# Expert-block pipeline: waits thinned on ScalarE, VectorE and TensorE, and the VectorE order within a slot rearranged

A Trainium2 kernel in raw Bass, reviewed for correctness before it was run.

## The reference

~~~python
import numpy as np
import jax
import jax.numpy as jnp
def _softmax(x, axis=-1):
    return jax.nn.softmax(x, axis=axis)
def _gelu(x):
    return jax.nn.gelu(x, approximate=True)
def _silu(x):
    return jax.nn.silu(x)
def _sigmoid(x):
    return jax.nn.sigmoid(x)
def _layernorm(x, axis=-1, eps=1e-05):
    m = jnp.mean(x, axis=axis, keepdims=True)
    v = jnp.var(x, axis=axis, keepdims=True)
    return (x - m) / jnp.sqrt(v + eps)
def _scatter_add(tgt, idx, src, axis=0):
    return tgt.at[idx].add(src)
def _segment_sum(src, seg, n):
    return jax.ops.segment_sum(src, seg, n)
kernel_name = 'mk_sandwich_d1_jaxref_r8_e0248d'
def setup_inputs(seed: int=0):
    np.random.seed(seed)
    _w = jnp.asarray
    def _L0_attn_setup():
        import jax, jax.numpy as jnp
        import numpy as np
        B, T, C = (4, 512, 128)
        key = jax.random.key(seed)
        ks = jax.random.split(key, 6)
        s = 1.0 / np.sqrt(C)
        x = jax.random.normal(ks[0], (B, T, C), dtype=jnp.float32)
        Wi = jax.random.uniform(ks[1], (C, C), jnp.float32, -s, s)
        bi = jax.random.uniform(ks[2], (C,), jnp.float32, -s, s)
        Wr = jax.random.uniform(ks[3], (C, C), jnp.float32, -s, s)
        br = jax.random.uniform(ks[4], (C,), jnp.float32, -s, s)
        cap_lambda = jax.random.uniform(ks[5], (1,), jnp.float32, 0.9, 0.999)
        return {'x': x, 'Wi': Wi, 'bi': bi, 'Wr': Wr, 'br': br, 'cap_lambda': cap_lambda}
    _L0_attn_in = _L0_attn_setup()
    def _L0_ffn_setup():
        import jax, jax.numpy as jnp
        import numpy as np
        E = 32
        K = 4
        H = 128
        I = 96
        ROUTED_SCALING_FACTOR = 1.0
        key = jax.random.key(seed)
        k0, k1, k2, k3, k4, k5 = jax.random.split(key, 6)
        return {'hidden_states': jax.random.normal(k0, (1, 256, H), jnp.float32), 'gate_w': jax.random.normal(k1, (E, H), jnp.float32) * 0.02, 'w1': jax.random.normal(k2, (E, H, I), jnp.float32) * 0.02, 'w3': jax.random.normal(k3, (E, H, I), jnp.float32) * 0.02, 'w2': jax.random.normal(k4, (E, I, H), jnp.float32) * 0.02, 'e_bias': jax.random.normal(k5, (E,), jnp.float32) * 0.02}
    _L0_ffn_in = _L0_ffn_setup()
    _d = {'L0_attn_x': _L0_attn_in['x'], 'L0_attn_Wi': _L0_attn_in['Wi'], 'L0_attn_bi': _L0_attn_in['bi'], 'L0_attn_Wr': _L0_attn_in['Wr'], 'L0_attn_br': _L0_attn_in['br'], 'L0_attn_cap_lambda': _L0_attn_in['cap_lambda'], 'L0_ffn_gate_w': _L0_ffn_in['gate_w'], 'L0_ffn_w1': _L0_ffn_in['w1'], 'L0_ffn_w3': _L0_ffn_in['w3'], 'L0_ffn_w2': _L0_ffn_in['w2'], 'L0_ffn_e_bias': _L0_ffn_in['e_bias']}
    _x0 = _d['L0_attn_x']
    _d['L0_attn_x'] = jax.random.normal(jax.random.fold_in(jax.random.key(seed), 1), (16, 256, 128), dtype=_x0.dtype)
    del _x0
    return _d
def reference(L0_attn_x, L0_attn_Wi, L0_attn_bi, L0_attn_Wr, L0_attn_br, L0_attn_cap_lambda, L0_ffn_gate_w, L0_ffn_w1, L0_ffn_w3, L0_ffn_w2, L0_ffn_e_bias):
    def _L0_attn_ref(x, Wi, bi, Wr, br, cap_lambda):
        import jax, jax.numpy as jnp
        import numpy as np
        B, T, C = (4, 512, 128)
        it = jax.nn.sigmoid(jnp.einsum('btc,dc->btd', x, Wi) + bi)
        rt = jax.nn.sigmoid(jnp.einsum('btc,dc->btd', x, Wr) + br)
        at = jnp.exp(-8.0 * jax.nn.softplus(cap_lambda) * rt)
        gx = jnp.sqrt(1.0 - at ** 2) * (it * x)
        def step(h, inp):
            a, g = inp
            h = a * h + g
            return (h, h)
        _, ys = jax.lax.scan(step, jnp.zeros((x.shape[0], x.shape[2]), x.dtype), (jnp.swapaxes(at, 0, 1), jnp.swapaxes(gx, 0, 1)))
        return jnp.swapaxes(ys, 0, 1)
    def _L0_ffn_ref(hidden_states, gate_w, w1, w3, w2, e_bias):
        import jax, jax.numpy as jnp
        import numpy as np
        E = 32
        K = 4
        H = 128
        I = 96
        ROUTED_SCALING_FACTOR = 1.0
        orig_shape = hidden_states.shape
        x = hidden_states.reshape(-1, orig_shape[-1])
        T = x.shape[0]
        router_logits = x @ gate_w.T
        scores = jax.nn.sigmoid(router_logits.astype(jnp.float32))
        _, topk_ids = jax.lax.top_k(scores + e_bias[None, :], K)
        topk_w = jnp.take_along_axis(scores, topk_ids, axis=1)
        topk_w = topk_w / jnp.sum(topk_w, axis=1, keepdims=True)
        combine = jnp.zeros((T, E), jnp.float32).at[jnp.arange(T)[:, None], topk_ids].add(topk_w)
        g = jnp.einsum('th,ehi->tei', x, w1)
        u = jnp.einsum('th,ehi->tei', x, w3)
        a = jax.nn.silu(g) * u * combine[:, :, None].astype(x.dtype)
        out = jnp.einsum('tei,eih->th', a, w2)
        out = out * ROUTED_SCALING_FACTOR
        return out.reshape(orig_shape)
    x = L0_attn_x
    x = x + _layernorm(_L0_attn_ref(_layernorm(x, axis=-1), L0_attn_Wi, L0_attn_bi, L0_attn_Wr, L0_attn_br, L0_attn_cap_lambda), axis=-1)
    x = x + _layernorm(_L0_ffn_ref(_layernorm(x, axis=-1), L0_ffn_gate_w, L0_ffn_w1, L0_ffn_w3, L0_ffn_w2, L0_ffn_e_bias), axis=-1)
    return x
_drawn_inputs = setup_inputs
def setup_inputs(seed=0):
    import zlib
    import numpy as np
    out = dict(_drawn_inputs(seed))
    spreads = {}
    factors = {'L0_attn_br': 4.451}
    for name, (base, spread) in spreads.items():
        noise = np.random.default_rng([zlib.crc32(name.encode()), seed]).standard_normal(out[name].shape)
        drawn = base * np.exp(spread * noise) if base else spread * noise
        out[name] = jnp.asarray(drawn.astype(out[name].dtype))
    for name, factor in factors.items():
        out[name] = (out[name] * factor).astype(out[name].dtype)
    return out
~~~

## The kernel before

This version passed the check below.

Parts that the change does not touch are left out, as marked.

~~~python
from contextlib import ExitStack
import concourse.bass as bass
from concourse import mybir
ALU = mybir.AluOpType
ACT = mybir.ActivationFunctionType
AX_X, AX_XY = mybir.AxisListType.X, mybir.AxisListType.XY
F32 = mybir.dt.float32
BF16 = mybir.dt.bfloat16
F16 = mybir.dt.float16
U32 = mybir.dt.uint32
I32 = mybir.dt.int32
P = 128
EPS = 1e-5
K = 4
GT = 4
HALVES = 2
SLOTS = 4
DVE_TABLES = 17
def sandwich_kernel(nc: bass.Bass, x, Wi, bi, Wr, br, cap, gate_w, w1, w3, w2, e_bias, out, xs, ys):
    B, T, C = x.shape
    E, _, I = w1.shape
    TILES = B * T // P
    G = TILES // GT
    GH = G // HALVES
    TH = TILES // HALVES
    GC = GT * P
    SEQ = T
    REGION = TH * P + P
    MAX_BLOCKS = ys[0].shape[0] // P
# ... lines 30 to 32 left out
    with ExitStack() as ctx:
        def sb(name, shape, dt=F32):
            return ctx.enter_context(nc.sbuf_tensor(name, shape, dt))
        def sem(name):
            return ctx.enter_context(nc.semaphore(name))
        bank = [ctx.enter_context(nc.psum_tensor(f"bank{i}", [P, 512], F32)) for i in range(8)]
# ... lines 39 to 90 left out
        xbT_h, xbT_l = sb("xbT_h", [C, 2, 2, P], F16), sb("xbT_l", [C, 2, 2, P], F16)
        act_t, silu2, act_a = (sb(n, [P, 2, 2, I]) for n in ("act_t", "silu2", "act_a"))
        act_h, act_l = sb("act_h", [P, 2, 2, I], F16), sb("act_l", [P, 2, 2, I], F16)
        aT, yb = sb("aT", [I, 2, 2, 2, P], F16), sb("yb", [P, 2, 2, C])
# ... lines 95 to 124 left out
        s_ys = [[sem(f"s_ys{h}_{p}") for p in range(2)] for h in range(HALVES)]
        b_xT, b_xh, b_xl, b_gu, b_tanh, b_silu, b_act, b_ah, b_al, b_aT, b_aTc, b_y, b_yc = (
            [sem(f"{n}{h}") for h in range(HALVES)] for n in (
                "b_xT", "b_xh", "b_xl", "b_gu", "b_tanh", "b_silu", "b_act", "b_ah", "b_al", "b_aT", "b_aTc", "b_y", "b_yc"))
        v_wmax, pe_wmax, v_wrow, pe_wrow, v_wscale, a_wh, v_wl = (sem(n) for n in (
            "v_wmax", "pe_wmax", "v_wrow", "pe_wrow", "v_wscale", "a_wh", "v_wl"))
# ... lines 131 to 133 left out
        def ge(eng, s, n):
            if not isinstance(n, int) or n > 0:
                eng.wait_ge(s, n)
        def wait_apart(eng, s, n):
            if not isinstance(n, int):
                eng.to_reg(n)
            eng.wait_ge(s_const, 2)
# ... lines 141 to 256 left out
        def _(act):
# ... lines 258 to 304 left out
                act.activation(stdh[:], mvh[:, :, 1], ACT.Sqrt, bias=eps_c[:]).then_inc(a_stdh, 1)
            def std_second(g):
                act.wait_ge(v_var2, g + 1)
                act.activation(std2[:], mv2[:, :, 1], ACT.Sqrt, bias=eps_c[:]).then_inc(a_std2, 1)
            def norm_mixed(g):
                act.wait_ge(v_shifth, g + 1)
                ge(act, v_x1, g)
                norm(hn, lambda j: ps_h[:, j * P:(j + 1) * P], rstdh, shifth).then_inc(a_hn, 1)
            def norm_second(g):
                act.wait_ge(v_shift2, g + 1)
                ge(act, pe_x2T, g)
                ge(act, a_x2c, g)
                norm(xn2, lambda j: x_sb[:, bass.ds(g * GT + j, 1), :].rearrange("p a c -> p (a c)"),
                     rstd2, shift2).then_inc(a_xn2, 1)
            def copy_second(g):
                act.wait_ge(pe_x2T, g + 1)
                ge(act, pe_logit, g)
                act.copy(xn2T[:], ps_x2T[:]).then_inc(a_x2T, 1)
            def keep_second(g):
                act.wait_ge(a_xn2, g + 1)
                act.copy(xn2_all[:, bass.ds(g * GT, GT), :], xn2[:]).then_inc(a_x2c, 1)
            def scores(g):
                act.wait_ge(pe_logit, g + 1)
                ge(act, v_chosen, g)
                act.activation(th[:].rearrange("p j e -> p (j e)"), ps_logit[:, 0:GT * E], ACT.Tanh,
                               scale=0.5).then_inc(a_th, 1)
            def step(s, mix, nxt, old, sec, rt):
                if mix:
                    gates(s)
                if rt:
                    scores(s - 3)
                if mix:
                    retained(s)
                if nxt:
                    std_first(s + 1)
                if mix:
                    root(s)
                if old:
                    std_mixed(s - 1)
                if sec:
                    std_second(s - 2)
                if nxt:
                    norm_first(s + 1)
                if old:
                    norm_mixed(s - 1)
                if sec:
                    norm_second(s - 2)
                if nxt:
                    copy_first(s + 1)
                if sec:
                    copy_second(s - 2)
                    keep_second(s - 2)
            std_first(0)
            norm_first(0)
            copy_first(0)
            for s in range(4):
                step(s, True, True, s >= 1, s >= 2, s >= 3)
            with act.Fori(4, G - 1) as s:
                step(s, True, True, True, True, True)
            act.wait_ge(v_wscale, 1)
            for s in range(G - 1, G + 3):
                e = slice((s - G + 1) * E // 4, (s - G + 2) * E // 4)
                act.activation(w13_h[:, e, :, :], w13_raw[:, e, :, :], ACT.Identity, scale=wscale[:, 0:1])
                act.activation(w2_h[:, e, :], w2_raw[:, e, :], ACT.Identity, scale=wscale[0:I, 1:2]).then_inc(a_wh, 1)
                step(s, s < G, False, s <= G, s <= G + 1, True)
            for h in range(HALVES):
                most = steps_value(act, h)
                act.preload_act_table(ACT.Tanh)
                def slot(t, p, on):
                    o = 1 - p
                    if on[4]:
                        act.wait_ge(b_aT[h], t - 3)
                        if on[6]:
                            act.wait_ge(b_y[h], t - 5)
                        act.copy(aT[:, p, :, :, :].rearrange("i b f t -> i (b f t)"),
                                 ps_aT[p][0:I, :].bitcast(F16)[:, 0:4 * P]).then_inc(b_aTc[h], 1)
                    if on[0]:
                        act.wait_ge(b_xT[h], t + 1)
                        act.copy(xbT_h[:, p, :, :].rearrange("c b t -> c (b t)"), ps_xbT[p][:, 0:2 * P]).then_inc(b_xh[h], 1)
                    if on[5]:
                        act.wait_ge(b_yc[h], t - 4)
                        act.dma_start(ys[h][bass.ds((t - 5) * (2 * P), 2 * P), :].rearrange("(b p) c -> p b c", p=P),
                                      yb[:, o, :, :]).then_inc(s_ys[h][o], 16)
                    if on[1]:
                        act.wait_ge(b_gu[h], t)
                        act.activation(act_t[:, o, :, :], ps_gu[o][:, 0:4 * I].rearrange(
                            "t (b w i) -> t b w i", b=2, w=2)[:, :, 0, :], ACT.Tanh, scale=wscale[:, 2:3]).then_inc(b_tanh[h], 1)
                for t in range(6):
                    if h and t == 4:
                        wait_apart(act, b_y[h - 1], most_before * 2 + 6)
                    slot(t, t % 2, stages(t))
                most_before = most
                with act.Fori(1, most + 1) as q:
                    for p in range(2):
                        slot(q * 2 + 4 + p, p, stages())
                for t in range(5):
                    slot(most * 2 + 6 + t, t % 2, stages(left=t))
            for g in range(G):
                act.wait_ge(c_ve, g + 1)
                act.activation(std3[:, g % 2, :], mv3[:, g % 2, :, 1], ACT.Sqrt, bias=eps_c[:]).then_inc(c_std, 1)
        @block.vector
        def _(dve):
            def bn(source, st):
                for j in range(GT):
                    ins = dve.bn_stats(st[:, j, :], source(j))
                return ins
            def aggregate(st, mv):
                for j in range(GT):
                    ins = dve.bn_aggr(mv[:, j, :], st[:, j, :])
                return ins
            def x_tile(g):
                return lambda j: x_sb[:, bass.ds(g * GT + j, 1), :].rearrange("p a c -> p (a c)")
            def stats_first(g):
                wait_apart(dve, s_x, 16 * (g + 1))
                bn(x_tile(g), st1).then_inc(v_st1, 1)
            def var_first(g):
                wait_apart(dve, v_st1, g + 1)
                ge(dve, v_shift1, g)
                aggregate(st1, mv1).then_inc(v_var1, 1)
            def rstd(g, a_std, r, std, v_rstd):
                dve.wait_ge(a_std, g + 1)
                dve.reciprocal(r[:], std[:]).then_inc(v_rstd, 1)
            def shift(g, v_rstd, r, mv, out, v_shift):
                dve.wait_ge(v_rstd, g + 1)
                dve.scalar_tensor_tensor(out=out[:], in0=mv[:, :, 0], scalar=-1.0, in1=r[:],
                                         op0=ALU.mult, op1=ALU.mult).then_inc(v_shift, 1)
            def recur(g):
                dve.wait_ge(a_gate, g + 1)
                dve.scalar_tensor_tensor(out=gated[:], in0=ti[:], scalar=1.0, in1=xnT[:],
                                         op0=ALU.add, op1=ALU.mult).then_inc(v_gated, 1)
                dve.wait_ge(v_gated, g + 1)
                dve.tensor_tensor(gx[:], bq[:], gated[:], ALU.mult).then_inc(v_gx, 1)
            def scan(g):
                dve.wait_ge(v_gx, g + 1)
                ge(dve, pe_h, g)
                for t in range(0, GC, SEQ):
                    ins = dve.tensor_tensor_scan(hT[:, t:t + SEQ], at[:, t:t + SEQ], gx[:, t:t + SEQ], 0.0,
                                                 ALU.mult, ALU.add)
                ins.then_inc(v_scan, 1)
            def add_mixed(g):
                dve.wait_ge(a_hn, g + 1)
                dve.tensor_tensor(x_sb[:, bass.ds(g * GT, GT), :], x_sb[:, bass.ds(g * GT, GT), :], hn[:],
                                  ALU.add).then_inc(v_x1, 1)
            def choose(g):
                dve.wait_ge(a_th, g + 1)
                dve.scalar_tensor_tensor(out=biased[:], in0=th[:], scalar=0.5,
                                         in1=ebias_half[:].unsqueeze(1).to_broadcast([P, GT, E]),
                                         op0=ALU.mult, op1=ALU.add).then_inc(v_biased, 1)
            def best(g):
                wait_apart(dve, v_biased, g + 1)
# ... lines 455 to 473 left out
            def weights_chosen(g):
                dve.tensor_tensor(chosen[:], hot_all[:, bass.ds(g * GT, GT), :, :],
                                  th[:].unsqueeze(2).to_broadcast([P, GT, K, E]), ALU.mult).then_inc(v_chosen, 1)
            def count(g, reset=0):
                dve.wait_ge(v_mask, g + 1)
# ... lines 479 to 487 left out
            def rows(g):
                dve.wait_ge(v_pos, g + 1)
                dve.tensor_tensor(picked[:], hot_all[:, bass.ds(g * GT, GT), :, :],
                                  pos[:].unsqueeze(2).to_broadcast([P, GT, K, E]), ALU.mult).then_inc(v_picked, 1)
                dve.wait_ge(v_wsel, g + 1)
                dve.tensor_scalar(wscore[:], wsel[:], 0.5, 0.5, ALU.mult, ALU.add).then_inc(v_wscore, 1)
                wait_apart(dve, v_picked, g + 1)
                group = row_f[:, bass.ds(g * GT, GT), :]
# ... lines 496 to 503 left out
            def step(s, mix, nxt, old, sec, rt, between=None, before=None):
# ... lines 505 to 549 left out
                if rt:
# ... lines 551 to 553 left out
                    dve.tensor_tensor(wt_all[:, bass.ds((s - 3) * GT, GT), :], wscore[:],
                                      winv[:].unsqueeze(2).to_broadcast([P, GT, K]), ALU.mult).then_inc(v_wt, 1)
                if mix:
                    recur(s)
                if mix:
                    scan(s)
            def tables(h):
# ... lines 561 to 572 left out
                link(dve.tensor_copy(nblk[:], nblk_i[:]))
                link(dve.tensor_tensor_scan(cum[:], ones_e[:], nblk[:], 0.0, ALU.mult, ALU.add))
                link(dve.tensor_scalar(past[:], cum[:], iota_p[:], None, ALU.is_le))
                link(dve.tensor_tensor(past_n[:], past[:], nblk[:], ALU.mult))
                link(dve.tensor_reduce(tcol[:, 0:1], past[:], AX_X, ALU.add))
                link(dve.tensor_reduce(tcol[:, 1:2], past_n[:], AX_X, ALU.add))
                link(dve.tensor_scalar(tcol[:, 2:3], tcol[:, 0:1], float(E - 1), None, ALU.min))
                link(dve.tensor_tensor(tcol[:, 3:4], iota_p[:], tcol[:, 1:2], ALU.subtract))
                link(dve.tensor_scalar(tcol[:, 4:5], tcol[:, 3:4], float(P), None, ALU.mult))
                link(dve.scalar_tensor_tensor(out=tcol[:, 5:6], in0=tcol[:, 0:1], scalar=float(REGION), in1=tcol[:, 4:5],
                                              op0=ALU.mult, op1=ALU.add))
                dve.tensor_tensor(past_n[:], cnt[:], region_e[:], ALU.add).then_inc(v_tcol, 1)
                link(dve.tensor_scalar(steps_u[:, 0:1], cum[0:1, E - 1:E], -1.0 - 2.0 * SLOTS, None, ALU.add))
# ... lines 586 to 593 left out
                dve.scalar_tensor_tensor(out=pack[h][:], in0=past[:], scalar=float(P), in1=region_e[:],
                                         op0=ALU.mult, op1=ALU.subtract).then_inc(v_shift, 1)
            def result_rows(groups):
                for g in groups:
# ... lines 598 to 602 left out
                    dve.tensor_tensor(shifts[:], hot_all[:, g * GT:(g + 1) * GT, :, :],
                                      pack[h][:].unsqueeze(1).unsqueeze(1).to_broadcast([P, GT, K, E]),
                                      ALU.mult).then_inc(l_pack, 1)
                    dve.wait_ge(l_pack, n + 1)
                    dve.tensor_reduce(shift_f[:], shifts[:], AX_X, ALU.add).then_inc(l_pack, 1)
                    dve.wait_ge(l_pack, n + 2)
                    dve.tensor_tensor(row_ys[:, g * GT * K:(g + 1) * GT * K].rearrange("p (j k) -> p j k", j=GT),
                                      row_f[:, g * GT:(g + 1) * GT, :], shift_f[:], ALU.add).then_inc(v_pack, 1)
            def weights_max(part):
                dve.wait_ge(s_wexp[part], 16)
                raw = w13_raw[:, :, part, :] if part < 2 else w2_raw
                dve.tensor_reduce(wmax[0:raw.shape[0], part:part + 1], raw, AX_XY, ALU.max,
                                  apply_absolute_value=True).then_inc(v_wmax, 1)
            def weights_scale():
                n = [0]
                def link(ins):
                    n[0] += 1
                    ins.then_inc(v_wrow, 1)
                    dve.wait_ge(v_wrow, n[0])
                dve.wait_ge(pe_wmax, 1)
                link(dve.tensor_reduce(wtop3[:], ps_setup[0:1, 0:3 * P].rearrange("a (w p) -> a w p", w=3), AX_X, ALU.max))
                link(dve.tensor_scalar(wtop[:], wtop3[:, 1:3], 2.0 ** -60, None, ALU.max))
                link(dve.tensor_tensor(wtop[:, 0:1], wtop[:, 0:1], wtop3[:, 0:1], ALU.max))
                link(dve.tensor_scalar(wpow[:].bitcast(U32), wtop[:].bitcast(U32), 0x7F800000, None, ALU.bitwise_and))
                link(dve.tensor_scalar(wrow[:, 4:6], wpow[:], 2.0, None, ALU.mult))
                link(dve.reciprocal(wrow[:, 0:2], wrow[:, 4:6]))
                link(dve.tensor_copy(wrow[:, 2:3], wpow[:, 0:1]))
                link(dve.tensor_tensor(wrow[:, 6:7], wrow[:, 4:5], wrow[:, 4:5], ALU.mult))
                link(dve.tensor_tensor(wrow[:, 3:4], wrow[:, 6:7], wpow[:, 1:2], ALU.mult))
            def weights_rest(quarter):
                dve.wait_ge(a_wh, quarter + 1)
                e = slice(quarter * E // 4, (quarter + 1) * E // 4)
                dve.scalar_tensor_tensor(out=w13_l[:, e, :, :], in0=w13_raw[:, e, :, :], scalar=wscale[:, 0:1],
                                         in1=w13_h[:, e, :, :], op0=ALU.mult, op1=ALU.subtract)
                dve.scalar_tensor_tensor(out=w2_l[:, e, :], in0=w2_raw[:, e, :], scalar=wscale[0:I, 1:2],
                                         in1=w2_h[:, e, :], op0=ALU.mult, op1=ALU.subtract).then_inc(v_wl, 1)
            stats_first(0)
            var_first(0)
            dve.wait_ge(s_small, 64)
            dve.memset(decay[:, 4:5], 0.25)
            dve.wait_ge(s_decay, 1)
            dve.scalar_tensor_tensor(out=decay[:, 5:6], in0=decay[:, 0:1], scalar=0.0, in1=decay[:, 3:4],
                                     op0=ALU.max, op1=ALU.add).then_inc(l_tab, 1)
            dve.wait_ge(l_tab, 1)
            dve.tensor_scalar(decay[:, 5:6], decay[:, 5:6], -4.0, None, ALU.mult).then_inc(s_decay, 1)
            dve.wait_ge(s_setT, 1)
            dve.tensor_copy(wiT[:], ps_setup[:, 0:P])
            dve.tensor_copy(wrT[:], ps_setup[:, P:2 * P])
            dve.tensor_copy(gateT[:], ps_setup[:, 2 * P:2 * P + E]).then_inc(s_wT, 1)
            dve.wait_ge(s_const, 2)
            dve.tensor_copy(ident_h[:], ident[:]).then_inc(s_wT, 1)
            dve.tensor_scalar(ebias_half[:], ebias[:], 0.5, None, ALU.add).then_inc(v_ebias, 1)
            dve.wait_ge(v_ebias, 1)
            rstd(0, a_std1, rstd1, std1, v_rstd1)
            shift(0, v_rstd1, rstd1, mv1, shift1, v_shift1)
            for s in range(4):
                step(s, True, True, s >= 1, s >= 2, s >= 3,
                     between=[None, lambda: weights_max(0), lambda: (weights_max(1), weights_max(2)), weights_scale][s])
            with dve.Fori(4, GH + 3) as s:
                step(s, True, True, True, True, True)
            dve.wait_ge(pe_wrow, 1)
            dve.tensor_copy(wscale[:, 0:4], ps_setup[:, 0:4]).then_inc(v_wscale, 1)
            for s in range(GH + 3, G + 3):
                step(s, s < G, s + 1 < G, s <= G, s <= G + 1, True, between=lambda: weights_rest(s - G + 1),
                     before=[lambda: tables(0), None, lambda: result_rows((0, 1)), lambda: result_rows((2, 3))][s - G + 1])
            tables(1)
            for h in range(HALVES):
                most = steps_value(dve, h)
                if h:
                    result_rows(range(GH, G))
                def slot(t, q, p, on):
                    gu = ps_gu[p][:, 0:4 * I].rearrange("t (b w i) -> t b w i", b=2, w=2)
                    if on[2]:
                        dve.wait_ge(b_tanh[h], t - 1)
                        dve.scalar_tensor_tensor(out=silu2[:, p, :, :], in0=act_t[:, p, :, :], scalar=1.0,
                                                 in1=gu[:, :, 0, :], op0=ALU.add, op1=ALU.mult).then_inc(b_silu[h], 1)
                    if on[0]:
                        dve.wait_ge(b_xh[h], t + 1)
                        dve.tensor_tensor(xbT_l[:, p, :, :].rearrange("c b t -> c (b t)"), ps_xbT[p][:, 0:2 * P],
                                          xbT_h[:, p, :, :].rearrange("c b t -> c (b t)"), ALU.subtract).then_inc(b_xl[h], 1)
                    if on[2]:
                        dve.wait_ge(b_silu[h], t - 1)
                        if on[4]:
                            dve.wait_ge(b_al[h], t - 3)
                        dve.tensor_tensor(act_a[:, p, :, :], silu2[:, p, :, :], gu[:, :, 1, :], ALU.mult).then_inc(b_act[h], 1)
                    if on[2]:
                        dve.wait_ge(b_act[h], t - 1)
                        if on[4]:
                            dve.wait_ge(b_aT[h], t - 3)
                        dve.tensor_copy(act_h[:, p, :, :], act_a[:, p, :, :]).then_inc(b_ah[h], 1)
                        dve.wait_ge(b_ah[h], t - 1)
                        dve.tensor_tensor(act_l[:, p, :, :], act_a[:, p, :, :], act_h[:, p, :, :], ALU.subtract).then_inc(b_al[h], 1)
                    if on[4]:
                        dve.wait_ge(b_y[h], t - 3)
                        if on[6]:
                            dve.wait_ge(s_ys[h][p], q * 16)
                        dve.tensor_copy(yb[:, p, :, :].rearrange("t b c -> t (b c)"), ps_y[p][:, 0:2 * P]).then_inc(b_yc[h], 1)
                for t in range(6):
                    if h and t == 4:
                        for p in range(2):
                            wait_apart(dve, s_ys[0][p], most_before * 16 + 48)
                    slot(t, t // 2 - 2, t % 2, stages(t))
                most_before = most
                with dve.Fori(1, most + 1) as q:
                    for p in range(2):
                        slot(q * 2 + 4 + p, q, p, stages())
                for t in range(4):
                    slot(most * 2 + 6 + t, most + 1 + t // 2, t % 2, stages(left=t))
            def combine(g, h):
                b = g % 2
                n = [g * (K + 1)]
                def link(ins):
                    n[0] += 1
                    ins.then_inc(l_mix, 1)
                    wait_apart(dve, l_mix, n[0])
                if g >= 2:
                    dve.wait_ge(c_fin, g - 1)
                if g < G - 1:
                    dve.wait_ge(s_yk[g], 16 * GT * K)
                for k in range(K):
                    if g == G - 1:
                        dve.wait_ge(s_last[k], 16 * GT)
                    for j in range(GT):
                        t = g * GT + j
                        y = yk[h][:, t - h * TH, k, :]
                        if k == 0:
                            ins = dve.tensor_scalar(mix[:, b, j, :], y, wt_all[:, t, 0:1], None, ALU.mult)
                        else:
                            ins = dve.scalar_tensor_tensor(out=mix[:, b, j, :], in0=y, scalar=wt_all[:, t, k:k + 1],
                                                           in1=mix[:, b, j, :], op0=ALU.mult, op1=ALU.add)
                    link(ins)
                link(bn(lambda j: mix[:, b, j, :], st3))
                aggregate(st3, mv3[:, b, :, :]).then_inc(c_ve, 1)
                assert n[0] == (g + 1) * (K + 1)
            def finish(g):
                b = g % 2
                dve.wait_ge(c_std, g + 1)
                dve.reciprocal(rstd3[:, b, :], std3[:, b, :]).then_inc(c_rstd, 1)
                dve.wait_ge(c_rstd, g + 1)
                for j in range(GT):
                    dve.tensor_scalar(mix[:, b, j, :], mix[:, b, j, :], mv3[:, b, j, 0:1], rstd3[:, b, j:j + 1],
                                      ALU.subtract, ALU.mult).then_inc(s_fin, 1)
                dve.wait_ge(s_fin, GT * (g + 1))
                dve.tensor_tensor(x_sb[:, g * GT:(g + 1) * GT, :], mix[:, b, :, :], x_sb[:, g * GT:(g + 1) * GT, :],
                                  ALU.add).then_inc(c_fin, 1)
            dve.tensor_scalar(wt_all[:], wt_all[:], wscale[:, 3:4], None, ALU.mult).then_inc(v_wt, 1)
            dve.wait_ge(v_wt, G + 1)
            for g in range(G):
                combine(g, g // GH)
                if g:
                    finish(g - 1)
            finish(G - 1)
        @block.tensor
        def _(pe):
            pe.wait_ge(s_const, 2)
            pe.wait_ge(s_wmix, 48)
            pe.transpose(ps_setup[:, 0:P], wi_raw[:], ident[:])
            pe.transpose(ps_setup[:, P:2 * P], wr_raw[:], ident[:])
            pe.transpose(ps_setup[:, 2 * P:2 * P + E], gate_raw[:], ident[0:E, 0:E]).then_inc(s_setT, 1)
            def turn_first(g):
# ... lines 763 to 778 left out
                pe.wait_ge(a_xn2, g + 1)
                ge(pe, a_x2T, g)
                for j in range(GT):
                    ins = pe.transpose(ps_x2T[:, j * P:(j + 1) * P], xn2[:, j, :], ident[:])
                ins.then_inc(pe_x2T, 1)
            def router(g):
                pe.wait_ge(a_x2T, g + 1)
                ge(pe, a_th, g)
                for j in range(GT):
                    ins = pe.matmul(ps_logit[:, j * E:(j + 1) * E], xn2T[:, j * P:(j + 1) * P], gateT[:],
                                    start=True, stop=True)
                ins.then_inc(pe_logit, 1)
            def positions(g, reset):
                pe.wait_ge(v_mask, g + 1)
                ge(pe, v_seen, g + reset)
                for j in range(GT):
                    dst = ps_pos[:, j * E:(j + 1) * E]
                    pe.matmul(dst, ones[:], seen[:], start=True, stop=False)
                    for i in range(j):
                        pe.matmul(dst, ones[:], mask[:, i, :], start=False, stop=False)
                    ins = pe.matmul(dst, before[:], mask[:, j, :], start=False, stop=True)
                ins.then_inc(pe_pos, 1)
            def tables(h):
                pe.wait_ge(v_seen, (h + 1) * GH + h)
                pe.matmul(ps_pos[:, 128:128 + E], ones[:], seen[:], start=True, stop=True).then_inc(pe_cnt, 1)
                pe.wait_ge(v_tcol, h + 1)
                pe.transpose(ps_setup[0:1, 0:P], tcol[:, 2:3], ident[:])
                pe.transpose(ps_setup[0:1, P:2 * P], tcol[:, 5:6], ident[:]).then_inc(pe_tab, 1)
            def step(s, mix, nxt, sec, rt, reset=0):
                if rt:
                    positions(s - 3, reset)
                if nxt:
                    turn_first(s + 1)
                if sec:
                    turn_second(s - 2)
                if mix:
                    mixed(s)
                if nxt:
                    mixer(s + 1)
                if sec:
                    router(s - 2)
            turn_first(0)
            pe.wait_ge(s_wT, 2)
            mixer(0)
            for s in range(4):
                step(s, True, True, s >= 2, s >= 3)
                if s == 2:
                    pe.wait_ge(v_wmax, 3)
                    for part in range(3):
                        ins = pe.transpose(ps_setup[0:1, part * P:(part + 1) * P], wmax[:, part:part + 1], ident[:])
                    ins.then_inc(pe_wmax, 1)
            pe.wait_ge(v_wrow, 9)
            pe.matmul(ps_setup[:, 0:4], ones_row[:], wrow[:, 0:4], start=True, stop=True).then_inc(pe_wrow, 1)
            with pe.Fori(4, GH + 3) as s:
                step(s, True, True, True, True)
            tables(0)
            for s in range(GH + 3, G + 3):
                step(s, s < G, s + 1 < G, s < G + 2, True, 1)
            tables(1)
            pe.wait_ge(v_wl, 4)
            experts = rows_loader(pe, "expert", 10, (0, 1, 2, 3, 6, 7, 8, 9))
            for h in range(HALVES):
                most = steps_value(pe, h)
                def slot(t, q, p, on, e_gu, e_y):
                    o = 1 - p
                    if on[0]:
                        for b in range(2):
                            pe.wait_ge(s_xb[h][2 * p + b], q * 16 + 48)
                            ins = pe.transpose(ps_xbT[p][:, b * P:(b + 1) * P], xb[:, 2 * p + b, :], ident[:])
                        ins.then_inc(b_xT[h], 1)
                    if on[1]:
                        pe.wait_ge(b_xl[h], t)
                        if on[3]:
                            pe.wait_ge(b_act[h], t - 2)
                        for b in range(2):
                            dst = ps_gu[o][:, b * 2 * I:(b + 1) * 2 * I]
                            w_h, w_l = (w13[:, bass.ds(e_gu[b], 1), f, :, :].rearrange("c a w i -> c (a w i)") for f in range(2))
                            pe.matmul(dst, xbT_h[:, o, b, :], w_h, start=True, stop=False)
                            pe.matmul(dst, xbT_h[:, o, b, :], w_l, start=False, stop=False)
                            ins = pe.matmul(dst, xbT_l[:, o, b, :], w_h, start=False, stop=True)
                        ins.then_inc(b_gu[h], 1)
                    if on[4]:
                        pe.wait_ge(b_aTc[h], t - 3)
                        if on[6]:
                            pe.wait_ge(b_yc[h], t - 5)
                        for b in range(2):
                            dst = ps_y[p][:, b * P:(b + 1) * P]
                            w_h, w_l = (w2s[:, bass.ds(e_y[b], 1), f, :].rearrange("i a c -> i (a c)") for f in range(2))
                            pe.matmul(dst, aT[:, p, b, 0, :], w_h, start=True, stop=False)
                            pe.matmul(dst, aT[:, p, b, 0, :], w_l, start=False, stop=False)
                            ins = pe.matmul(dst, aT[:, p, b, 1, :], w_h, start=False, stop=True)
                        ins.then_inc(b_y[h], 1)
                    if on[3]:
                        pe.wait_ge(b_al[h], t - 2)
                        aT16 = ps_aT[o][0:I, :].bitcast(F16)
                        for b in range(2):
                            for f, part in enumerate((act_h, act_l)):
                                at16 = (2 * b + f) * P
                                ins = pe.transpose(aT16[:, at16:at16 + P], part[:, o, b, :], ident_h[:])
                        ins.then_inc(b_aT[h], 1)
                def step(t, q, on0, on1):
                    if isinstance(q, int) and q == -2:
                        e = [None] * 6 + experts(expert_of[h], 0, E - 1)[0:2]
                    elif isinstance(q, int) and q == -1:
                        e = [None] * 4 + experts(expert_of[h], 2, E - 1)[0:4]
                    else:
                        e = experts(expert_of[h], q * SLOTS, E - 1)
                    e_y, e_gu = e[0:4], e[4:8]
                    slot(t, q, 0, on0, e_gu[0:2], e_y[0:2])
                    slot(t + 1, q, 1, on1, e_gu[2:4], e_y[2:4])
                for t in (0, 2, 4):
                    if h and t == 4:
                        wait_apart(pe, b_yc[h - 1], most_before * 2 + 6)
                    step(t, t // 2 - 2, stages(t), stages(t + 1))
                most_before = most
                with pe.Fori(1, most + 1) as q:
                    step(q * 2 + 4, q, stages(), stages())
                for t in (0, 2):
                    step(most * 2 + 6 + t, most + 1 + t // 2, stages(left=t), stages(left=t + 1))
_INS = ["L0_attn_x", "L0_attn_Wi", "L0_attn_bi", "L0_attn_Wr", "L0_attn_br", "L0_attn_cap_lambda",
        "L0_ffn_gate_w", "L0_ffn_w1", "L0_ffn_w3", "L0_ffn_w2", "L0_ffn_e_bias"]
def kernel(**inputs):
    import numpy as _np
    import concourse.bacc as _bacc
    from concourse import mybir as _mybir
    from concourse.bass_utils import run_bass_kernel_spmd as _run
    nc = _bacc.Bacc("TRN2", target_bir_lowering=False, num_devices=1)
    arrays, args = {}, []
    for name in _INS:
        a = _np.ascontiguousarray(inputs[name])
        arrays[f"in_{name}_dram"] = a
        args.append(nc.dram_tensor(f"in_{name}_dram", a.shape, _mybir.dt.from_np(a.dtype), kind="ExternalInput").ap())
    shape = inputs["L0_attn_x"].shape
    experts = inputs["L0_ffn_gate_w"].shape[0]
    fp32 = _mybir.dt.float32
    args.append(nc.dram_tensor("out_0_dram", shape, fp32, kind="ExternalOutput").ap())
    tokens = shape[0] * shape[1] // HALVES
    blocks = -(-(tokens * K // P + experts - 1) // SLOTS) * SLOTS
    for kind, rows in (("xs", (experts + 1) * (tokens + P)), ("ys", blocks * P)):
        args.append([nc.dram_tensor(f"{kind}{h}_dram", (rows, shape[2]), fp32, kind="Internal").ap() for h in range(HALVES)])
    sandwich_kernel(nc, *args)
    r = _run(nc, [arrays], core_ids=[0])
    return r.results[0]["out_0_dram"]
~~~

## The change

The change cuts semaphore waits from the software pipeline that runs the routed experts. Within a slot, VectorE now finishes both reads of the gate/up PSUM bank before it produces the low half of the next transposed block. The existing `b_xl` wait on TensorE then also covers the bank's reuse. Three other reuse waits are dropped, or kept only for the drain slots, because a wait already present is meant to imply them.

~~~diff
--- before.py
+++ after.py
@@ -373,10 +373,8 @@
                 def slot(t, p, on):
                     o = 1 - p
                     if on[4]:
                         act.wait_ge(b_aT[h], t - 3)
-                        if on[6]:
-                            act.wait_ge(b_y[h], t - 5)
                         act.copy(aT[:, p, :, :, :].rearrange("i b f t -> i (b f t)"),
                                  ps_aT[p][0:I, :].bitcast(F16)[:, 0:4 * P]).then_inc(b_aTc[h], 1)
                     if on[0]:
                         act.wait_ge(b_xT[h], t + 1)
@@ -675,20 +673,20 @@
                     if on[2]:
                         dve.wait_ge(b_tanh[h], t - 1)
                         dve.scalar_tensor_tensor(out=silu2[:, p, :, :], in0=act_t[:, p, :, :], scalar=1.0,
                                                  in1=gu[:, :, 0, :], op0=ALU.add, op1=ALU.mult).then_inc(b_silu[h], 1)
+                    if on[2]:
+                        dve.wait_ge(b_silu[h], t - 1)
+                        if on[4]:
+                            dve.wait_ge(b_al[h], t - 3)
+                        dve.tensor_tensor(act_a[:, p, :, :], silu2[:, p, :, :], gu[:, :, 1, :], ALU.mult).then_inc(b_act[h], 1)
                     if on[0]:
                         dve.wait_ge(b_xh[h], t + 1)
                         dve.tensor_tensor(xbT_l[:, p, :, :].rearrange("c b t -> c (b t)"), ps_xbT[p][:, 0:2 * P],
                                           xbT_h[:, p, :, :].rearrange("c b t -> c (b t)"), ALU.subtract).then_inc(b_xl[h], 1)
                     if on[2]:
-                        dve.wait_ge(b_silu[h], t - 1)
-                        if on[4]:
-                            dve.wait_ge(b_al[h], t - 3)
-                        dve.tensor_tensor(act_a[:, p, :, :], silu2[:, p, :, :], gu[:, :, 1, :], ALU.mult).then_inc(b_act[h], 1)
-                    if on[2]:
                         dve.wait_ge(b_act[h], t - 1)
-                        if on[4]:
+                        if not on[0]:
                             dve.wait_ge(b_aT[h], t - 3)
                         dve.tensor_copy(act_h[:, p, :, :], act_a[:, p, :, :]).then_inc(b_ah[h], 1)
                         dve.wait_ge(b_ah[h], t - 1)
                         dve.tensor_tensor(act_l[:, p, :, :], act_a[:, p, :, :], act_h[:, p, :, :], ALU.subtract).then_inc(b_al[h], 1)
@@ -847,10 +845,8 @@
                             ins = pe.transpose(ps_xbT[p][:, b * P:(b + 1) * P], xb[:, 2 * p + b, :], ident[:])
                         ins.then_inc(b_xT[h], 1)
                     if on[1]:
                         pe.wait_ge(b_xl[h], t)
-                        if on[3]:
-                            pe.wait_ge(b_act[h], t - 2)
                         for b in range(2):
                             dst = ps_gu[o][:, b * 2 * I:(b + 1) * 2 * I]
                             w_h, w_l = (w13[:, bass.ds(e_gu[b], 1), f, :, :].rearrange("c a w i -> c (a w i)") for f in range(2))
                             pe.matmul(dst, xbT_h[:, o, b, :], w_h, start=True, stop=False)
@@ -858,10 +854,8 @@
                             ins = pe.matmul(dst, xbT_l[:, o, b, :], w_h, start=False, stop=True)
                         ins.then_inc(b_gu[h], 1)
                     if on[4]:
                         pe.wait_ge(b_aTc[h], t - 3)
-                        if on[6]:
-                            pe.wait_ge(b_yc[h], t - 5)
                         for b in range(2):
                             dst = ps_y[p][:, b * P:(b + 1) * P]
                             w_h, w_l = (w2s[:, bass.ds(e_y[b], 1), f, :].rearrange("i a c -> i (a c)") for f in range(2))
                             pe.matmul(dst, aT[:, p, b, 0, :], w_h, start=True, stop=False)
~~~

## The check

The check is the build for the chip, then a run in the instruction-level simulator with its race detector on. The run must end, and the outputs must be finite and agree with the reference within bounds. The ways it can end:

A. it passes
B. a data race: two accesses to the same memory (SBUF, PSUM or DRAM) that nothing orders, a PSUM bank conflict among them
C. a semaphore race: a wait that different increments can meet, or an increment or clear that is not ordered with a wait and can change what the wait sees
D. deadlock or hang: instructions wait on each other for ever, whether the build finds the cycle, the simulator stops, or the run times out
E. NaN or inf turns up in an output or on the way
F. wrong values: finite, but they differ from the reference by more than the check allows
G. a read of memory that was never written or still holds another tile's data, or an access out of bounds
H. the build refuses the kernel: no space, an operand or instruction that the hardware rules do not allow, or a check of the builder such as low-precision accumulation
I. the chip stops the program with an error

## The review, before the run

Notation: slot t, p = t%2, o = 1-p. Stage i handles item t-i, and N = `most*2+6` items run per half. The body of `stages` is not shown. Its uses fit "item t-i exists": t >= i while filling, all true in `Fori`, left < i while draining.

**Gate/up bank, PE wait on `b_act` removed.** Slot t writes item t-1 into `ps_gu[o]`, last used by item t-3. Its readers are ACT's tanh and DVE's `silu2` and `act_a`, the DVE pair in DVE slot t-1. DVE order there is now `silu2`(t-3), `act_a`(t-3), `xbT_l`(t-1). PE still has `pe.wait_ge(b_xl[h], t)`, met only by that `xbT_l`, so both DVE reads are over. The tanh read precedes them through `b_tanh`. At t=3, `b_xl` >= 3 comes from DVE slot 2, after `act_a`(0). In the old order `xbT_l` came before `act_a`, so the removal depends on the move, and the move is made.

**`act_t` reuse.** ACT overwrites item t-3's buffer after `b_gu` >= t. That follows `b_xl` >= t and therefore `silu2`(t-3).

**`aT`, ACT wait on `b_y` removed.** ACT overwrites `aT[p]` for item t-4; PE read it for item t-6 in PE slot t-2. ACT waits for `b_aT` >= t-3, raised by the transposes of item t-4 in PE slot t-1. PE emits on[4] before on[3], so the y matmuls of items t-6 and t-5 come earlier. The Trainium skill's TensorE page says matmuls finish in program order.

**`ps_y`, PE wait on `b_yc` removed.** This place deserves the least trust. PE writes item t-4; DVE's `yb` copy read item t-6 in DVE slot t-2, raising `b_yc` to t-5.
- Steady state: `b_xl` >= t comes from DVE slot t-1, which is later.
- Drain slots N+1 to N+3 have no on[1], and `act_l` precedes the `yb` copy, so `b_al` does not help either.
- What remains is `b_aTc` >= t-3 from ACT slot t. In slot t-1 ACT ran `act.wait_ge(b_yc[h], t - 4)`, which is t-5 in this slot's terms, ahead of its store.
- For N+1: ACT slot N waits for N-4, which is item N-5, the one needed. N+2 and N+3 need N-3 and N-2, and ACT slots N+1 and N+2 wait for exactly those.
- The wait stands before a DMA issue, but in the same ACT instruction stream as the later copy.

**`act_h`/`act_l`, `b_aT` wait now under `if not on[0]`.** DVE overwrites item t-4, read by the PE transposes in slot t-1. With on[0], DVE has just passed `b_xh` >= t+1. ACT raises that after its on[4] block, which waits for `b_aT` >= t-3. At t=4 that is `b_aT` >= 1, as needed. At t=2 and 3 there is no earlier item in this half. Draining slots N and N+1 take the explicit wait, with the old value.

**Same-engine hazards.** `silu2` to `act_a` keeps `b_silu`. `act_a` to `act_h` keeps `b_act`, and `act_h` to `act_l` keeps `b_ah`. `act_a` over its previous contents keeps `b_al` >= t-3, which also covers `act_l`'s read of the old `act_h`.

**In-order completion as evidence.** The passing version already signals only the last of several instructions, for example the `wiT`, `wrT`, `gateT` copies with one `s_wT`, the `w13_h`/`w2_h` pair with one `a_wh`, and each matmul group. It also uses transitive ordering: `xbT_l` reuse goes through `b_tanh`.

**Half boundary.** The on[6] waits never fired for t < 6. The explicit t == 4 waits on `b_y[h-1]`, `b_yc[h-1]` and `s_ys[0][p]` remain. DVE's drain ends after `b_y` = N, covering `act_h` and `act_l`.

**Counts and deadlock.** No increment was added or removed. `act_a` moves ahead of a cross-engine wait and needs only DVE's own signals plus the already awaited tanh, so no new cycle appears.

**Banks, values, shapes.** The two parities of `ps_gu` and of `ps_y` are indexed separately and the slices are unchanged. Arithmetic, dtypes and operands are identical.

Chances: A 92%, B 5%, C 1%, D 1%, E 0%, F 1%, G 0%, H 0%, I 0%.

Forecast: A

## The result

The version passed the check.

## An earlier try

An earlier version of this change failed with a data race:

~~~text
RaceCondition: Single-core race (core 0)
WRITE(act_h) without proper synchronization with prior op READ(act_h) which is PE instruction #944, but this WRITE is only synchronized with PE instructions through #943.
Prior Instruction I-4347 :  PE Matmult wait:S[b_al0]>=R[PE_tmp_4344] out=[dt.float16@bank4_set:[[1024, 96], [1, 128]]] in=[dt.float16@ident_h_set:[[128, 128], [1, 128]], dt.float16@act_h_set:[[384, 128], [1, 96]]] start_tensor_calc=True stop_tensor_calc=True is_transpose=True tile_size=(128, 128) tile_position=(0, 0) 
Current Instruction I-2953 : DVE TensorCopy wait:S[b_act0]>=R[DVE_tmp_2943] out=[dt.float16@act_h_set:[[384, 128], [1, 192]]] in=[dt.float32@act_a_set:[[384, 128], [1, 192]]]  update:S[b_ah0]++1
~~~

From that version to this one:

~~~diff
--- before.py
+++ after.py
@@ -679,18 +679,20 @@
                         if on[4]:
                             dve.wait_ge(b_al[h], t - 3)
                         dve.tensor_tensor(act_a[:, p, :, :], silu2[:, p, :, :], gu[:, :, 1, :], ALU.mult).then_inc(b_act[h], 1)
                     if on[0]:
                         dve.wait_ge(b_xh[h], t + 1)
                         dve.tensor_tensor(xbT_l[:, p, :, :].rearrange("c b t -> c (b t)"), ps_xbT[p][:, 0:2 * P],
                                           xbT_h[:, p, :, :].rearrange("c b t -> c (b t)"), ALU.subtract).then_inc(b_xl[h], 1)
                     if on[2]:
                         dve.wait_ge(b_act[h], t - 1)
+                        if not on[0]:
+                            dve.wait_ge(b_aT[h], t - 3)
                         dve.tensor_copy(act_h[:, p, :, :], act_a[:, p, :, :]).then_inc(b_ah[h], 1)
                         dve.wait_ge(b_ah[h], t - 1)
                         dve.tensor_tensor(act_l[:, p, :, :], act_a[:, p, :, :], act_h[:, p, :, :], ALU.subtract).then_inc(b_al[h], 1)
                     if on[4]:
                         dve.wait_ge(b_y[h], t - 3)
                         if on[6]:
                             dve.wait_ge(s_ys[h][p], q * 16)
                         dve.tensor_copy(yb[:, p, :, :].rearrange("t b c -> t (b c)"), ps_y[p][:, 0:2 * P]).then_inc(b_yc[h], 1)
                 for t in range(6):
~~~

## Which parts matter

Each of these was run through the same check:

- the change without its part at lines 377 to 378 (from `if on[6]:`) of the kernel before: passed the check
- the change without its part at lines 679 to 679 (from `if on[0]:`) of the kernel before: deadlocked ("DeadlockException: Deadlock detected! / simulate(): machine quiescent with 30 timeline(s) still parked — deadlock: /   core 0 I-1631: parked on SemWait { wait: SyncWait { sync_type: semaphore, id: 213, ant_name: Some("b_aT0"), wait_mode: sem_ge_imm, wait_value: Some(1), wait_reg: None }, receive_overhead_ns: 8 }")
- the change without its part at lines 684 to 690 (from `dve.wait_ge(b_silu[h], t - 1)`) of the kernel before: failed with a data race ("RaceCondition: Single-core race (core 0) / WRITE(act_a) without proper synchronization with prior op WRITE(act_a) which is DVE instruction #560, but this WRITE is only synchronized with DVE instructions through #559. / Prior Instruction I-2845 : DVE TensorTensor wait:S[b_silu0]>=1 out=[dt.float32@act_a_set:[[384, 128], [1, 192]]] in=[dt.float32@silu2_set:[[384, 128], [1, 192]], dt.float32@bank2_set+96:[[512, 128], [192, 2], [1, 96]]] op=AluOpType.mult  update:S[b_act0]++1")

## Why

Notation as in the review: slot t, p = t%2, o = 1-p, stage i handles item t-i, N = `most*2+6`. The body of `stages` is left out above, and this reading of it is taken from its uses.

**`act_h` reuse: decided by the earlier try.** In slot t DVE overwrites `act_h[:, p]` with item t-2. PE's transposes of item t-4 read that buffer in PE slot t-1, last in the slot, and raise `b_aT` to t-3.

While on[0] holds, DVE has just passed `dve.wait_ge(b_xh[h], t + 1)`. ACT raises that count in its slot t, after its on[4] block, which opens with `act.wait_ge(b_aT[h], t - 3)`. So the transposes are over.

In draining slots ACT raises no `b_xh`. DVE's `b_tanh` >= t-1 comes from ACT slot t-1, which waited only for `b_aT` >= t-4. DVE's last `b_y` wait, in its slot t-1, reaches PE's y matmuls of PE slot t-1, and the transposes follow those in code.

The earlier try had no `b_aT` wait in this DVE code and raced on this buffer: `WRITE(act_h) without proper synchronization with prior op READ(act_h)`, synchronized one PE instruction short. The place can be counted out:
- The printed target is a register, so the slot is not an unrolled filling slot.
- `act_h_set` has no offset, so p = 0.
- The difference that cleared the race acts only where on[0] is false.
- The draining slots with on[2] are N and N+1, and N is even, so this is slot N.

`if not on[0]:` with `dve.wait_ge(b_aT[h], t - 3)` covers both slots.

**Gate/up bank.** Slot t of PE writes `ps_gu[o]` with item t-1, over item t-3. DVE slot t-1 now reads the bank in `silu2` and `act_a`, then raises `b_xl` through `xbT_l`. PE's `pe.wait_ge(b_xl[h], t)` therefore follows both reads. ACT's tanh read precedes them through `b_tanh`. With the old DVE order and the `b_act` wait gone, `b_xl` would rise before `act_a` had read the bank. That combination was not run.

**The two halves of the move.** Without the insertion at line 679, no instruction raises `b_act`. In code order, DVE slot 2 has `dve.wait_ge(b_act[h], t - 1)`, target 1. PE slot 3 has `pe.wait_ge(b_al[h], t - 2)` ahead of the transposes. ACT slot 4 has `act.wait_ge(b_aT[h], t - 3)`. DVE waits for an increment that no longer exists, PE waits for DVE's `b_al`, and ACT waits for PE's `b_aT`. The printed parked wait, `b_aT0` with value 1, matches ACT's.

Without the part at 684 to 690, `act_a` is written twice in a slot. The prior instruction waits for `b_silu0` >= 1, which is slot 2. No wait on the first write stands before the second, so the detector reports WRITE after WRITE. Both runs show that the halves belong together; neither tests the new order itself.

**`aT` reuse.** ACT's copy waits for `b_aT` >= t-3, from transposes in PE slot t-1 that come after the y matmuls which read `aT[p]`. The version that kept the `b_y` wait passed and so did the one that dropped it, so that wait is redundant in this run.

**`ps_y` reuse.** PE slot t overwrites item t-6, whose copy raises `b_yc` to t-5. PE waits for `b_aTc` >= t-3 from ACT slot t. In slot t-1 ACT passed `act.wait_ge(b_yc[h], t - 4)`, which is t-5 counted from slot t. This holds in draining slots N+1 to N+3 too, where on[1] and its `b_xl` wait are gone. Moving ACT's store, with that wait, after the next slot's copy would break it there (not run).

**Not settled.** Neither PE removal, `b_act` or `b_yc`, was tried alone. Their explanation is a trace of the code, backed only by the clean runs of the whole version and of the one that kept ACT's `b_y` wait, both of which contain both removals. One set of inputs, and so one pair of `most` values, was run as far as is shown.

## On a chip

No run on a chip is shown. In draining slots N+1 to N+3 the `ps_y` order rests on ACT's `b_yc` wait in front of `act.dma_start` holding back ACT's next copy, and the Trainium skill's "Advanced Engine Details and Errata" says other engine instructions can be read and queued while the sequencer executes a control instruction, so whether the chip holds that copy is left open. A missed order there would let TensorE write the bank while VectorE reads it, which the skill's "PSUM — Partial Sum Buffer" page describes as a hardware collision error with wrong data.

## The review in hindsight

The review forecast the pass, and its trace agrees with the runs. The step that decided it is the `act_h`/`act_l` paragraph: ACT raises `b_xh` "after its on[4] block, which waits for `b_aT` >= t-3", and "Draining slots N and N+1 take the explicit wait, with the old value." The earlier try lacked that wait and raced on `act_h` in a draining slot, so the paragraph closed the place where the change had broken before.

The gate/up paragraph also tied the two edits together: "the removal depends on the move, and the move is made." No run tests that dependence by itself.

The review gave least trust to `ps_y`. That concern was reasonable, since the argument runs through three engines and a wait that belongs to a store. The failure shown lay at the `act_h` guard instead, which the review traced correctly but ranked lower. Its finding that the `aT` wait was implied is borne out: the version keeping the wait and the version dropping it both passed.

There is no real flaw in the argument.

## What to carry to other kernels

When a wait is dropped because another wait implies it, check that the other wait is still executed in every filling and draining slot. In the earlier try the implying `b_xh` wait vanished with on[0], and the race appeared in the drain. For each such chain, write down which slot of the middle engine raises the count and what that engine had waited for by then: a count from one slot earlier fell one `b_aT` short. When an instruction that raises a semaphore is moved, check that it stands exactly once: its absence deadlocked here and its duplicate raced.
